# A change to a kernel

A Trainium2 kernel in raw Bass. Each change is traced through the code before it is run; then its result is given, and at the end why.

## The inputs

From the reference program:

~~~python
kernel_name = 'mk_xattn_ffn_d1_seqx_r4_8d5bec'
~~~

The reference program's inputs, by name, type and shape:

~~~text
x: float32 [64, 128, 256]
ctx_768: float32 [64, 128, 192]
L0_xattn_Wq: float32 [256, 1024]
L0_xattn_Wk: float32 [192, 1024]
L0_xattn_Wv: float32 [192, 1024]
L0_xattn_Wo: float32 [1024, 256]
L0_xattn_bo: float32 [256]
L0_xattn_q_down: float32 [256, 32]
L0_xattn_q_up: float32 [32, 1024]
L0_xattn_q_alpha: float32 [1]
L0_xattn_k_down: float32 [192, 32]
L0_xattn_k_up: float32 [32, 1024]
L0_xattn_k_alpha: float32 [1]
L0_xattn_v_down: float32 [192, 32]
L0_xattn_v_up: float32 [32, 1024]
L0_xattn_v_alpha: float32 [1]
L0_xattn_o_down: float32 [1024, 32]
L0_xattn_o_up: float32 [32, 256]
L0_xattn_o_alpha: float32 [1]
L0_xattn_Wk_ipa: float32 [192, 1024]
L0_xattn_Wv_ipa: float32 [192, 1024]
L0_ffn_w1: float32 [1024, 256]
L0_ffn_conv_w: float32 [1024, 1, 3]
L0_ffn_conv_b: float32 [1024]
L0_ffn_w2: float32 [256, 1024]
~~~

## The kernel

This version passes the check below. Parts that the changes do not touch are left out, as marked.

~~~python
from contextlib import ExitStack
import concourse.bass as bass
from concourse import mybir
F32 = mybir.dt.float32
F32R = mybir.dt.float32r
BF16 = mybir.dt.bfloat16
ALU = mybir.AluOpType
ACT = mybir.ActivationFunctionType
AX = mybir.AxisListType
P = 128
SEQS, TOK, DM = 64, 128, 256
CD = 192
HEADS, DH = 16, 64
ID = HEADS * DH
RANK = 32
IPA = 4
ORG = TOK - IPA
HID = 1024
NB = 4
GROUPS = SEQS // NB
T = NB * TOK
PAIRS = HEADS // 2
QUADS = HEADS // 4
CHUNKS = QUADS * NB
HALVES = 2 * CHUNKS
CT = HID // P
LN_EPS = 1e-5
CLIP = 1e-5
MAGIC = 12582912.0
UNITS = 2 + 6 * QUADS
U_Q, U_K, U_V = (0, 3), (1, 4), (2, 5)
N_STATS, N_VAR, N_POW, N_NORM = 0, 2, 3, 5
N_XT = 8
N_CSPLIT = 10
N_KI = 6
N_Q, N_K, N_V = (10, 14), (11, 15), (13, 16)
N_QUAD = (0, 8, 16, 23)
M_X2 = (4, 6)
M_STATS = 7
M_POW, M_NORM = 8, 9
M_QT, M_BC1 = 12, 13
M_F1 = 14
M_TILE = (0, 1, 3, 4, 6, 7, 9, 10)
M_HMAX = M_F1 + M_TILE[-1] + 4
M_HT, M_BC2 = M_HMAX + 2, M_HMAX + 3
M_Q2 = M_HMAX + 4
M_F2 = (M_Q2 + 3, M_Q2 + 5)
Q2_DVE = len(range(0, CT, 3))
FINISH_HALVES = M_F2[1] + 2
class At:
    def __init__(self, off, reg=None, lo=None, hi=None):
        self.off, self.reg = off, reg
        self.lo, self.hi = (off, off) if reg is None else (lo, hi)
    def shift(self, k):
        return At(self.off + k, self.reg, self.lo + k, self.hi + k)
    def exists(self, first=0):
        return self.lo >= first and self.hi < GROUPS
    def count(self, per, k):
        return per * self.off + k if self.reg is None else self.reg * per + (per * self.off + k)
def chunk_at(g, s):
    return (g.shift(-1), s + CHUNKS) if s < 0 else (g, s)
def quad_at(n):
    return N_QUAD.index(n) if n in N_QUAD else None
def tile_at(n):
    return M_TILE.index(n) if n in M_TILE else -1
def need(eng, sem, value):
    if isinstance(value, int) and value <= 0:
        return
    eng.wait_ge(sem, value)
def run_groups(eng, steps):
    for g in (0, 1):
        for n in range(HALVES):
            steps(At(g), n)
    with eng.Fori(2, GROUPS - 1) as reg:
        for n in range(HALVES):
            steps(At(0, reg, 2, GROUPS - 2), n)
    for g in (GROUPS - 1, GROUPS, GROUPS + 1):
        for n in range(HALVES):
            steps(At(g), n)
def program(nc, x, ctxT, cipaT, Wq, Wk, Wv, Wo, bo, q_downT, q_up, k_downT, k_up, v_downT, v_up, o_downT, o_up,
            alphas, Wk_ipa, Wv_ipa, w1T, conv_w, conv_b, w2T, out):
    with ExitStack() as ctx:
        def sb(name, shape, dt=F32):
            return ctx.enter_context(nc.sbuf_tensor(name, shape, dt))
        def sem(name):
            return ctx.enter_context(nc.semaphore(name))
        WQ = [sb(f"WQ{i}", [P, 2, ID], F32R) for i in "hl"]
        WK = [sb(f"WK{i}", [P, ID], F32R) for i in "hl"]
        WKR = [sb(f"WKR{i}", [P, ID], F32R) for i in "hl"]
        WV = [sb(f"WV{i}", [P, ID], F32R) for i in "hl"]
        WVR = [sb(f"WVR{i}", [P, ID], F32R) for i in "hl"]
        WO = [sb(f"WO{i}", [P, PAIRS, DM], F32R) for i in "hl"]
        W1 = sb("W1", [P, 2, HID], BF16)
        W2 = sb("W2", [P, CT, DM], BF16)
        BO = sb("BO", [P, DM])
        CW = sb("CW", [P, CT, 3])
        CB = sb("CB", [P, CT])
        WD = sb("WD", [P, 2])
        IDF = sb("IDF", [P, P])
        IDB = sb("IDB", [P, P], BF16)
        ONES = sb("ONES", [P, P])
        HALF = sb("HALF", [P, NB])
        XIN = sb("XIN", [P, NB, DM])
        CRAW = sb("CRAW", [P, T])
        RRAW = sb("RRAW", [P, T])
        XT = [sb(f"XT{i}", [P, 2, T], F32R) for i in "hl"]
        CTH = [sb(f"CT{i}", [P, T], F32R) for i in "hl"]
        KI = sb("KI", [P, PAIRS, NB * IPA])
        CTR = sb("CTR", [P, T], F32R)
        QM = sb("QM", [P, PAIRS, 2, T])
        KT = sb("KT", [P, PAIRS, NB, TOK])
        V = sb("V", [P, NB, ID])
        SM = [sb(f"SM{i}", [P, 4, TOK]) for i in range(2)]
        PT = sb("PT", [P, 4, TOK])
        OT = [[sb(f"OT{i}{c}", [P, 2, TOK], F32R) for c in range(2)] for i in "hl"]
        MX = [sb(f"MX{i}", [P, 8]) for i in range(2)]
        SU = [sb(f"SU{i}", [P, 8]) for i in range(2)]
        RC = [sb(f"RC{i}", [P, 8]) for i in range(2)]
        XRES = sb("XRES", [P, NB, DM])
        X2 = sb("X2", [P, NB, DM])
        Q1T = sb("Q1T", [P, 2, T], BF16)
        BC = sb("BC", [P, T])
        GBS = sb("GBS", [P, 4, NB, TOK])
        GB = [GBS[:, i] for i in range(4)]
        H = sb("H", [P, CT, T])
        BS = [sb(f"BS{i}", [P, NB, 6]) for i in range(2)]
        MV = [sb(f"MV{i}", [P, NB, 2]) for i in range(2)]
        VE = [sb(f"VE{i}", [P, NB]) for i in range(2)]
        RS = [sb(f"RS{i}", [P, NB]) for i in range(2)]
        AM = [sb(f"AM{i}", [P, NB]) for i in range(2)]
        AR = [sb(f"AR{i}", [P, NB]) for i in range(2)]
        AS = [sb(f"AS{i}", [P, NB]) for i in range(2)]
        AD = [sb(f"AD{i}", [P, NB]) for i in range(2)]
        SMALL = sb("SMALL", [P, 8])
        IDLE = [sb(f"IDLE{i}", [P, QUADS + 1]) for i in range(2)]
# ... lines 136 to 138 left out
        OUTT = H[:, 0:NB, T // 2:T]
        DIAG, HM = GB[0], GB[1]
        PS = ctx.enter_context(nc.psum_tensor("PS", [P, 8, 512], F32))
        psS = PS[:, 0, :].rearrange("p (h k) -> p h k", h=4)
        psT = PS[:, 1, :].rearrange("p (h k) -> p h k", h=4)
        psO = PS[:, 2, 0:2 * TOK].rearrange("p (a k) -> p a k", a=2)
        psY = [PS[:, 3 + i, :].rearrange("p (b d) -> p b d", b=2) for i in range(2)]
        psU = [PS[:, 5 + i, :] for i in range(2)]
# ... lines 147 to 156 left out
        x_in, c_in = sem("x_in"), sem("c_in")
        ln1_stats, ln1_mv, ln1_var, ln1_rstd, ln1_done = (sem(n) for n in ("ln1_stats", "ln1_mv", "ln1_var", "ln1_rstd", "ln1_done"))
        unit_full = sem("unit_full")
        unit_free = [sem(f"unit_free{i}") for i in range(2)]
        xt_high = sem("xt_high")
        c_high, c_low, c_split = sem("c_high"), sem("c_low"), sem("c_split")
        ki_in = sem("ki_in")
        kipa_in = sem("kipa_in")
        vipa_in = [sem(f"vipa_in{q}") for q in range(QUADS)]
        s_full, max_done, sub_done, exp_done, sum_done, rec_done, p_done = (
            sem(n) for n in ("s_full", "max_done", "sub_done", "exp_done", "sum_done", "rec_done", "p_done"))
        t_full, pt_done, o_full, ot_high, ot_done, y_done = (
            sem(n) for n in ("t_full", "pt_done", "o_full", "ot_high", "ot_done", "y_done"))
        xres_in, xres_done, x2_done = sem("xres_in"), sem("xres_done"), sem("x2_done")
# ... lines 171 to 175 left out
        f1_full, g_done, t1_done, t2_done, t3_done, th_done, h_done = (
            sem(n) for n in ("f1_full", "g_done", "t1_done", "t2_done", "t3_done", "th_done", "h_done"))
# ... lines 178 to 182 left out
        vipa_dram = nc.dram_tensor("v_ipa_rows", [SEQS * IPA, ID], F32, kind="Internal").ap()
        kipa_dram = nc.dram_tensor("k_ipa_columns", [GROUPS, P, PAIRS * NB * IPA], F32, kind="Internal").ap()
# ... lines 185 to 209 left out
        DU_O = len(du)
        DU_N = DU_O + 4
# ... lines 212 to 218 left out
        def _(sp):
            def rows(t, r, src):
                return sp.dma_start(t[0:r, :], src)
# ... lines 222 to 245 left out
            def seqs(t, g):
                v = t.rearrange("(g b) t d -> g t b d", b=NB)
                return v[g.off if g.reg is None else g.reg + g.off]
            def project(g, n):
                if n == 0:
                    need(sp, unit_full, g.count(UNITS, 2 - UNITS))
                    sp.dma_start(XIN[:], seqs(x, g)).then_inc(x_in, 16)
                    need(sp, c_split, g.count(1, 0))
                    i = g.off if g.reg is None else g.reg + g.off
                    sp.dma_start(CRAW[:], ctxT[i][0:P, :]).then_inc(c_in, 16)
                    sp.dma_start(RRAW[0:64, :], ctxT[i][P:CD, :]).then_inc(c_in, 16)
                    sp.dma_start(RRAW[64:128, :], ctxT[i][P:CD, :]).then_inc(c_in, 16)
                if n == N_KI:
                    need(sp, kipa_in, g.count(QUADS, 0))
                    i = g.off if g.reg is None else g.reg + g.off
                    sp.dma_start(KI[:].rearrange("p k n -> p (k n)"), kipa_dram[i]).then_inc(ki_in, 16)
                q = quad_at(n - N_K[0])
                if q is not None:
                    need(sp, o_full, g.count(CHUNKS, 4 * q + NB - CHUNKS))
                    rows_of = vipa_dram.rearrange("(g b j) n -> g j b n", b=NB, j=IPA)
                    i = g.off if g.reg is None else g.reg + g.off
                    sp.dma_start(V[ORG:TOK, :, 256 * q:256 * q + 256],
                                 rows_of[i][:, :, 256 * q:256 * q + 256]).then_inc(vipa_in[q], 16)
            def attend(g, n):
                if n == 12 and g.exists():
                    need(sp, x2_done, g.count(2, 0))
                    sp.dma_start(XRES[:], seqs(x, g)).then_inc(xres_in, 16)
            def finish(g, n):
                if n == FINISH_HALVES - 1:
                    sp.wait_ge(fin_done, g.count(2, 2))
                    sp.dma_start(seqs(out, g), OUTT).then_inc(out_done, 16)
            for n in range(HALVES):
                project(At(0), n)
            def steps(g, n):
                attend(g, n)
                if g.exists():
                    project(g, n + HALVES)
                if g.shift(1).exists(1):
                    project(g.shift(1), n)
                if g.shift(-2).exists():
                    finish(g.shift(-2), n + HALVES)
                if g.shift(-1).exists():
                    finish(g.shift(-1), n)
# ... lines 289 to 291 left out
        def _(pe):
# ... lines 293 to 308 left out
            for i in range(12):
# ... lines 310 to 314 left out
                else:
                    a, c = divmod(i - PAIRS, 2)
                    mm(bank, ci_t[:, P * a:P * a + P], wvi_raw[:, 512 * c:512 * c + 512], start=True, stop=False)
                    mm(bank, cir_t[0:64, P * a:P * a + P], wvir_raw[0:64, 512 * c:512 * c + 512], start=False, stop=True).then_inc(kv_full, 1)
            def unit(g, u):
                need(pe, unit_free[u % 2], g.count(UNITS // 2, u // 2))
                return psU[u % 2]
            def project(g, n):
                if n in (N_XT, N_XT + 1):
                    k = n - N_XT
                    pe.wait_ge(ln1_done, g.count(1, 1))
                    bank = unit(g, k)
                    for b in range(NB):
                        m = pe.transpose(bank[:, TOK * b:TOK * b + TOK], XIN[:, b, P * k:P * k + P], IDF[:])
                    m.then_inc(unit_full, 1)
                for a in range(2):
                    q = quad_at(n - N_Q[a])
                    if q is not None:
                        tile = 2 * q + a
                        if tile == 0:
                            pe.wait_ge(unit_free[1], g.count(UNITS // 2, 1))
                        bank = unit(g, 2 + 6 * q + U_Q[a])
                        parts = [(w, xt, k) for k in range(2) for w, xt in ((0, 0), (0, 1), (1, 0))]
                        for i, (w, xt, k) in enumerate(parts):
                            m = mm(bank, WQ[w][:, k, P * tile:P * tile + P], XT[xt][:, k, :], start=(i == 0), stop=(i == 5))
                        m.then_inc(unit_full, 1)
                    q = quad_at(n - N_K[a])
                    if q is not None:
                        tile = slice(P * (2 * q + a), P * (2 * q + a) + P)
                        pe.wait_ge(c_split, g.count(1, 1))
                        bank = unit(g, 2 + 6 * q + U_K[a])
                        parts = [(WK[0], CTH[0]), (WK[0], CTH[1]), (WK[1], CTH[0]), (WKR[0], CTR), (WKR[1], CTR)]
                        for i, (w, c) in enumerate(parts):
                            m = mm(bank, w[:, tile], c[:], start=(i == 0), stop=(i == 4))
                        m.then_inc(unit_full, 1)
                    q = quad_at(n - N_V[a])
                    if q is not None:
                        bank = unit(g, 2 + 6 * q + U_V[a])
                        cols = slice(256 * q, 256 * q + 256)
                        parts = [(CTH[0], WV[0]), (CTH[1], WV[0]), (CTH[0], WV[1]), (CTR, WVR[0]), (CTR, WVR[1])]
                        for b in range(2):
                            tok = slice(TOK * (2 * a + b), TOK * (2 * a + b) + TOK)
                            for i, (c, w) in enumerate(parts):
                                m = mm(bank[:, 256 * b:256 * b + 256], c[:, tok], w[:, cols], start=(i == 0), stop=(i == 4))
                        m.then_inc(unit_full, 1)
            def attend(g, n):
                s, half = divmod(n, 2)
                if half == 0:
                    gc, c = chunk_at(g, s - 2)
                    if gc.exists():
                        pe.wait_ge(p_done, gc.count(CHUNKS, c + 1))
                        for h in range(4):
                            m = pe.transpose(psT[:, h, :], SM[c % 2][:, h, :], IDF[:])
                        m.then_inc(t_full, 1)
                    if g.exists():
                        q, b = divmod(s, NB)
                        if b == 0:
                            u = 2 + 6 * q
                            pe.wait_ge(unit_free[0], g.count(UNITS // 2, (u + U_K[1]) // 2 + 1))
                            pe.wait_ge(unit_free[1], g.count(UNITS // 2, (u + U_Q[1]) // 2 + 1))
                            pe.wait_ge(kipa_in, g.count(QUADS, q + 1))
                        need(pe, exp_done, g.count(CHUNKS, s))
                        for h in range(4):
                            m = mm(psS[:, h, :], QM[:, 2 * q + h // 2, h % 2, TOK * b:TOK * b + TOK],
                                   KT[:, 2 * q + h // 2, b, :], start=True, stop=True)
                        m.then_inc(s_full, 1)
                    gc, c = chunk_at(g, s - 3)
                    if gc.exists():
                        q, b = divmod(c, NB)
                        pe.wait_ge(ot_done, gc.count(CHUNKS, c + 1))
                        if q == 0 and b % 2 == 0:
                            need(pe, x2_done, gc.count(2, b // 2 - 1))
                        parts = [(ot, w, a) for ot, w in ((0, 0), (0, 1), (1, 0)) for a in range(2)]
                        for i, (ot, w, a) in enumerate(parts):
                            m = mm(psY[b // 2][:, b % 2, :], OT[ot][c % 2][:, a, :], WO[w][:, 2 * q + a, :],
                                   start=(q == 0 and i == 0 and b % 2 == 0), stop=(q == QUADS - 1 and i == 5),
                                   skip_group_check=True)
                        m.then_inc(y_done, 1)
                else:
                    gc, c = chunk_at(g, s - 2)
                    if gc.exists():
                        q, b = divmod(c, NB)
                        pe.wait_ge(pt_done, gc.count(CHUNKS, c + 1))
                        need(pe, ot_done, gc.count(CHUNKS, c))
                        if b == 0:
                            u = 2 + 6 * q
                            pe.wait_ge(unit_free[0], gc.count(UNITS // 2, (u + U_V[0]) // 2 + 1))
                            pe.wait_ge(unit_free[1], gc.count(UNITS // 2, (u + U_V[1]) // 2 + 1))
                            pe.wait_ge(vipa_in[q], gc.count(16, 16))
                        for h in range(4):
                            r = DH * (h % 2)
                            m = mm(psO[r:r + DH, h // 2, :], V[:, b, DH * (4 * q + h):DH * (4 * q + h) + DH],
                                   PT[:, h, :], start=True, stop=True)
                        m.then_inc(o_full, 1)
            def finish(g, n):
                if n == M_QT:
                    pe.wait_ge(q1_done, g.count(1, 1))
                    need(pe, fin_done, g.count(2, 0))
                    bank = psF.bitcast(BF16).rearrange("p (k b t) -> p k b t", k=2, b=NB)
                    for k in range(2):
                        for b in range(NB):
                            m = pe.transpose(bank[:, k, b, :], Q1[:, b, P * k:P * k + P], IDB[:])
                    m.then_inc(q1t_full, 1)
                if n == M_BC1:
                    pe.wait_ge(diag_done, g.count(2, 1))
                    pe.wait_ge(q1t_done, g.count(1, 1))
                    mm(psF, ONES[:], DIAG.rearrange("p b t -> p (b t)"), start=True, stop=True).then_inc(bc_full, 1)
                j = tile_at(n - M_F1)
                if 0 <= j < CT:
                    if j == 0:
                        pe.wait_ge(bc_done, g.count(2, 1))
                    else:
                        pe.wait_ge(g_done, g.count(CT, j))
                    for k in range(2):
                        m = mm(psF, W1[:, k, P * j:P * j + P], Q1T[:, k, :], start=(k == 0), stop=(k == 1))
                    m.then_inc(f1_full, 1)
                if n == M_HT:
                    pe.wait_ge(hm_done, g.count(NB, NB))
                    for b in range(NB):
                        m = pe.transpose(psF[:, TOK * b:TOK * b + TOK], HM[:, b, :], IDF[:])
                    m.then_inc(ht_full, 1)
                if n == M_BC2:
                    pe.wait_ge(diag_done, g.count(2, 2))
                    mm(psF, ONES[:], DIAG.rearrange("p b t -> p (b t)"), start=True, stop=True).then_inc(bc_full, 1)
                for c in range(2):
                    if n == M_F2[c]:
                        if c == 0:
                            pe.wait_ge(q2_done, g.count(CT, CT))
                        else:
                            pe.wait_ge(fin_done, g.count(2, 1))
                        for b in range(2):
                            tok = slice(TOK * (2 * c + b), TOK * (2 * c + b) + TOK)
                            for j in range(CT):
                                m = mm(psF[:, DM * b:DM * b + DM], Q2[j][:, tok], W2[:, j, :], start=(j == 0), stop=(j == CT - 1))
                        m.then_inc(f2_full, 1)
# ... lines 450 to 457 left out
            pe.wait_ge(wscale, 4)
            def steps(g, n):
                attend(g, n)
                if g.exists():
                    project(g, n + HALVES)
                if g.shift(1).exists(1):
                    project(g.shift(1), n)
                if g.shift(-2).exists():
                    finish(g.shift(-2), n + HALVES)
                if g.shift(-1).exists():
                    finish(g.shift(-1), n)
            run_groups(pe, steps)
        @block.scalar
        def _(act):
# ... lines 472 to 474 left out
            for i in range(12):
                act.wait_ge(kv_full, i + 1)
                bank = PS[:, 6 + i % 2, :]
                if i < PAIRS:
                    act.activation(ki_all[:, :, i, :], bank[:, 0:256].rearrange("p (g n) -> p g n", g=GROUPS), ACT.Identity).then_inc(kv_used, 1)
                else:
                    a, c = divmod(i - PAIRS, 2)
                    act.activation(vi_t[:, a, 512 * c:512 * c + 512], bank, ACT.Identity).then_inc(kv_used, 1)
            def project(g, n):
                if n in (N_XT, N_XT + 1):
                    k = n - N_XT
                    act.wait_ge(unit_full, g.count(UNITS, k + 1))
                    act.activation(XT[0][:, k, :], psU[k], ACT.Identity).then_inc(xt_high, 1)
                for a in range(2):
                    q = quad_at(n - N_Q[a] - 1)
                    if q is not None:
                        u = 2 + 6 * q + U_Q[a]
                        act.wait_ge(unit_full, g.count(UNITS, u + 1))
                        act.activation(QM[0:64, 2 * q + a, 0, :], psU[u % 2][0:64, :], ACT.Identity)
                        act.activation(QM[64:128, 2 * q + a, 1, :], psU[u % 2][64:128, :], ACT.Identity).then_inc(unit_free[u % 2], 1)
                    q = quad_at(n - N_K[a] - 1)
                    if q is not None:
                        u = 2 + 6 * q + U_K[a]
                        act.wait_ge(unit_full, g.count(UNITS, u + 1))
                        act.activation(KT[:, 2 * q + a, :, 0:ORG], psU[u % 2].rearrange("p (b t) -> p b t", b=NB)[:, :, 0:ORG],
                                       ACT.Identity).then_inc(unit_free[u % 2], 1)
            def attend(g, n, half_of):
                s = n // 2
                gc, c = chunk_at(g, s - 2)
                if half_of == "pt" and gc.exists():
                    act.wait_ge(t_full, gc.count(CHUNKS, c + 1))
                    act.activation(PT[:], psT, ACT.Identity).then_inc(pt_done, 1)
                if half_of == "ot" and gc.exists():
                    act.wait_ge(o_full, gc.count(CHUNKS, c + 1))
                    act.activation(OT[0][c % 2][:], psO, ACT.Identity).then_inc(ot_high, 1)
                if half_of == "exp" and g.exists():
                    act.wait_ge(sub_done, g.count(CHUNKS, s + 1))
                    for h in range(4):
                        act.activation(SM[s % 2][:, h, 0:ORG], psS[:, h, 0:ORG], ACT.Exp, bias=MX[s % 2][:, h:h + 1],
                                       accum_out=SU[s % 2][:, h:h + 1])
                    act.activation(SM[s % 2][:, :, ORG:TOK], SM[s % 2][:, :, ORG:TOK], ACT.Exp).then_inc(exp_done, 1)
            def finish(g, n):
                if n == M_QT + 1:
                    act.wait_ge(q1t_full, g.count(1, 1))
                    act.activation(Q1T[:].rearrange("p k t -> p (k t)"), psF.bitcast(BF16), ACT.Identity).then_inc(q1t_done, 1)
                for c, m in enumerate((M_BC1 + 1, M_BC2 + 1)):
                    if n == m:
                        act.wait_ge(bc_full, g.count(2, c + 1))
                        if c == 0:
                            need(act, q2_done, g.count(CT, 0))
                        else:
                            act.wait_ge(g_done, g.count(CT, CT))
                        act.activation(BC[:], psF, ACT.Identity).then_inc(bc_done, 1)
                j = tile_at(n - M_F1 - 1)
                if 0 <= j < CT:
                    act.wait_ge(g_done, g.count(CT, j + 1))
                    if j < NB:
                        need(act, out_done, g.count(16, 0))
                    act.activation(H[:, j, :].rearrange("p (b t) -> p b t", b=NB), GB[j % 4], ACT.Identity,
                                   bias=CB[:, j:j + 1], scale=CW[:, j, 1:2]).then_inc(t1_done, 1)
                j = tile_at(n - M_F1 - 3)
                if 0 <= j < CT:
                    act.wait_ge(t3_done, g.count(CT, j + 1))
                    act.activation(GB[j % 4], H[:, j, :].rearrange("p (b t) -> p b t", b=NB), ACT.Tanh,
                                   scale=0.5).then_inc(th_done, 1)
# ... lines 540 to 544 left out
            def steps(g, n):
                if n % 2 == 0:
                    attend(g, n, "pt")
                if g.exists():
                    project(g, n + HALVES)
                if g.shift(1).exists(1):
                    project(g.shift(1), n)
                if g.shift(-2).exists():
                    finish(g.shift(-2), n + HALVES)
                if g.shift(-1).exists():
                    finish(g.shift(-1), n)
                attend(g, n, "ot" if n % 2 else "exp")
            run_groups(act, steps)
        @block.vector
        def _(dve):
# ... lines 560 to 570 left out
            def low_part(i):
                raw, high, lo_, factor = splits[i]
                dve.wait_ge(w_high, i + 1)
                dve.scalar_tensor_tensor(out=lo_, in0=raw, scalar=factor, in1=high.bitcast(F32),
                                         op0=ALU.mult, op1=ALU.subtract).then_inc(w_low, 1)
# ... lines 576 to 611 left out
            def stats(g, i, src, b):
                dve.bn_stats(BS[i][:, b, :], src[:, b, :])
            def variance(g, i, stats_sem, mv_sem, var_sem):
                dve.wait_ge(stats_sem, g.count(1, 1))
                dve.memset(IDLE[0][:, i:i + 1], 0.0)
                for b in range(NB):
                    m = dve.bn_aggr(MV[i][:, b, :], BS[i][:, b, :])
                m.then_inc(mv_sem, 1)
                dve.wait_ge(mv_sem, g.count(1, 1))
                dve.tensor_scalar(VE[i][:], MV[i][:, :, 1], LN_EPS, None, ALU.add).then_inc(var_sem, 1)
            def normalise(i, dst, src):
                for b in range(NB):
                    m = dve.tensor_scalar(dst[:, b, :], src[:, b, :], MV[i][:, b, 0:1], RS[i][:, b:b + 1],
                                          ALU.subtract, ALU.mult)
                return m
# ... lines 627 to 639 left out
            def project(g, n):
                if n in (N_STATS, N_STATS + 1):
                    if n == N_STATS:
                        dve.wait_ge(x_in, g.count(16, 16))
                    for b in range(2 * (n - N_STATS), 2 * (n - N_STATS) + 2):
                        m = dve.bn_stats(BS[0][:, b, :], XIN[:, b, :])
                    if n == N_STATS + 1:
                        m.then_inc(ln1_stats, 1)
                if n == N_VAR:
                    variance(g, 0, ln1_stats, ln1_mv, ln1_var)
                if n == N_NORM:
                    dve.wait_ge(ln1_rstd, g.count(1, 1))
                    normalise(0, XIN, XIN).then_inc(ln1_done, 1)
                if n in (N_XT + 1, N_XT + 2):
                    k = n - N_XT - 1
                    dve.wait_ge(unit_full, g.count(UNITS, k + 1))
                    dve.wait_ge(xt_high, g.count(2, k + 1))
                    dve.tensor_tensor(XT[1][:, k, :], psU[k], XT[0][:, k, :].bitcast(F32), ALU.subtract).then_inc(unit_free[k], 1)
                for a in range(2):
                    q = quad_at(n - N_V[a] - 1)
                    if q is not None:
                        u = 2 + 6 * q + U_V[a]
                        dve.wait_ge(unit_full, g.count(UNITS, u + 1))
                        dve.tensor_copy(V[0:ORG, 2 * a:2 * a + 2, 256 * q:256 * q + 256],
                                        psU[u % 2][0:ORG, :].rearrange("p (b n) -> p b n", b=2)).then_inc(unit_free[u % 2], 1)
            def attend_low(g, s):
                gc, c = chunk_at(g, s - 2)
                if gc.exists():
                    dve.wait_ge(ot_high, gc.count(CHUNKS, c + 1))
                    dve.tensor_tensor(OT[1][c % 2][:], psO, OT[0][c % 2][:].bitcast(F32), ALU.subtract).then_inc(ot_done, 1)
            def attend(g, s):
                gc, c = chunk_at(g, s - 1)
                if g.exists():
                    dve.wait_ge(s_full, g.count(CHUNKS, s + 1))
                    dve.tensor_reduce(MX[s % 2][:, 4:8], psS[:, :, ORG:TOK], AX.X, ALU.max, negate=True).then_inc(max_done, 1)
                    dve.tensor_reduce(MX[s % 2][:, 0:4], psS[:, :, 0:ORG], AX.X, ALU.max, negate=True)
                if gc.exists():
                    dve.wait_ge(exp_done, gc.count(CHUNKS, c + 1))
                    dve.tensor_reduce(SU[c % 2][:, 4:8], SM[c % 2][:, :, ORG:TOK], AX.X, ALU.add).then_inc(sum_done, 1)
                if g.exists():
                    dve.wait_ge(max_done, g.count(CHUNKS, s + 1))
                    dve.tensor_tensor(SM[s % 2][:, :, ORG:TOK], psS[:, :, ORG:TOK],
                                      MX[s % 2][:, 4:8].unsqueeze(2).broadcast_to([P, 4, IPA]), ALU.add).then_inc(sub_done, 1)
                if gc.exists():
                    dve.wait_ge(sum_done, gc.count(CHUNKS, c + 1))
                    dve.reciprocal(RC[c % 2][:], SU[c % 2][:]).then_inc(rec_done, 1)
            def finish(g, n):
# ... lines 687 to 710 left out
                if n == M_NORM + 1:
# ... lines 712 to 715 left out
                    m.then_inc(q1_scaled, 1)
                    dve.wait_ge(q1_scaled, g.count(1, 1))
                    dve.tensor_scalar(Q1, XN2, MAGIC, None, ALU.subtract).then_inc(q1_done, 1)
                j = tile_at(n - M_F1 - 3)
                if 0 <= j < CT:
                    dve.wait_ge(th_done, g.count(CT, j + 1))
                    y = H[:, j, :].rearrange("p (b t) -> p b t", b=NB)
                    dve.scalar_tensor_tensor(out=y, in0=GB[j % 4], scalar=1.0, in1=y, op0=ALU.add, op1=ALU.mult).then_inc(h_done, 1)
                j = tile_at(n - M_F1 - 2)
                if 0 <= j < CT:
                    dve.wait_ge(t2_done, g.count(CT, j + 1))
                    y = H[:, j, :].rearrange("p (b t) -> p b t", b=NB)
                    dve.scalar_tensor_tensor(out=y[:, :, 0:TOK - 1], in0=GB[j % 4][:, :, 1:TOK], scalar=CW[:, j, 2:3],
                                              in1=y[:, :, 0:TOK - 1], op0=ALU.mult, op1=ALU.add).then_inc(t3_done, 1)
                j = tile_at(n - M_F1 - 1)
                if 0 <= j < CT:
# ... lines 732 to 736 left out
                if 0 <= j < CT:
# ... lines 738 to 740 left out
                    if j >= 4:
                        dve.wait_ge(h_done, g.count(CT, j - 3))
                    dve.tensor_tensor(GB[j % 4].rearrange("p b t -> p (b t)"), psF, BC[:], ALU.mult).then_inc(g_done, 1)
                if n in (M_HMAX, M_HMAX + 1):
                    if n == M_HMAX:
                        dve.wait_ge(h_done, g.count(CT, CT))
                    for b in range(2 * (n - M_HMAX), 2 * (n - M_HMAX) + 2):
                        dve.tensor_reduce(HM[:, b, :], H[:, :, TOK * b:TOK * b + TOK].rearrange("p j t -> p t j"), AX.X, ALU.max,
                                          apply_absolute_value=True).then_inc(hm_done, 1)
                if n == M_HT:
                    dve.wait_ge(ht_full, g.count(1, 1))
# ... lines 752 to 769 left out
            def steps(g, n):
                if n % 2 == 0:
                    attend(g, n // 2)
                else:
                    attend_low(g, n // 2)
                if g.shift(-2).exists():
                    finish(g.shift(-2), n + HALVES)
                if g.exists():
                    project(g, n + HALVES)
                if g.shift(1).exists(1):
                    project(g.shift(1), n)
                if g.shift(-1).exists():
                    finish(g.shift(-1), n)
            run_groups(dve, steps)
        @block.gpsimd
        def _(pool):
# ... lines 786 to 792 left out
            def carrier(g, i):
                if g.reg is not None:
                    pool.tensor_tensor(IDLE[1][:, i:i + 1], HALF[:, 0:1], HALF[:, 0:1], ALU.add)
            def project(g, n):
                if n == N_POW:
                    pool.wait_ge(ln1_var, g.count(1, 1))
                    pool.tensor_tensor(RS[0][:], VE[0][:], HALF[:], ALU.pow).then_inc(ln1_rstd, 1)
                if n == N_CSPLIT:
                    pool.wait_ge(c_in, g.count(48, 48))
                    need(pool, unit_full, g.count(UNITS, 0))
                    carrier(g, QUADS)
                    pool.tensor_copy(CTH[0][:], CRAW[:])
                    pool.tensor_copy(CTR[:], RRAW[:]).then_inc(c_high, 1)
                    pool.wait_ge(c_high, g.count(1, 1))
                    pool.tensor_tensor(CTH[1][:], CRAW[:], CTH[0][:].bitcast(F32), ALU.subtract).then_inc(c_low, 1)
                    pool.wait_ge(c_low, g.count(1, 1))
                    pool.tensor_tensor(CTR[64:128, :], RRAW[64:128, :], CTR[64:128, :].bitcast(F32), ALU.subtract).then_inc(c_split, 1)
                    pool.wait_ge(c_split, g.count(1, 1))
                q = quad_at(n - N_V[0])
                if q is not None:
                    pool.wait_ge(ki_in, g.count(16, 16))
                    need(pool, s_full, g.count(CHUNKS, 4 * q + NB - CHUNKS))
                    carrier(g, q)
                    for a in range(2 * q, 2 * q + 2):
                        m = pool.tensor_copy(KT[:, a, :, ORG:TOK], KI[:, a, :].rearrange("p (b j) -> p b j", b=NB))
                    m.then_inc(kipa_in, 1)
            def attend(g, n):
                s, half = divmod(n, 2)
                gc, c = chunk_at(g, s - 1)
                if half == 1 and gc.exists():
                    pool.wait_ge(rec_done, gc.count(CHUNKS, c + 1))
                    for i, part in enumerate((SM[c % 2][:, :, 0:ORG], SM[c % 2][:, :, ORG:TOK])):
                        shape = [P, 4, (ORG, IPA)[i]]
                        m = pool.tensor_tensor(part, part, RC[c % 2][:, 4 * i:4 * i + 4].unsqueeze(2).broadcast_to(shape), ALU.mult)
                    m.then_inc(p_done, 1)
                if n in (16, 18, 20, 22) and g.exists():
                    b = (n - 16) // 2
                    pool.wait_ge(xres_in, g.count(16, 16))
                    pool.tensor_tensor(XRES[:, b, :], XRES[:, b, :], BO[:], ALU.add).then_inc(xres_done, 1)
            def finish(g, n):
                if n == M_POW:
                    pool.wait_ge(ln2_var, g.count(1, 1))
                    pool.tensor_tensor(RS[1][:], VE[1][:], HALF[:], ALU.pow).then_inc(ln2_rstd, 1)
                for j in range(CT):
                    if n == M_Q2 + j // 3 and j % 3:
                        pool.wait_ge(bc_done, g.count(2, 2))
                        if j >= 4:
                            pool.wait_ge(q2_done, g.count(CT, j - 3))
                        pool.tensor_tensor(GB[j % 4].rearrange("p b t -> p (b t)"), H[:, j, :], BC[:], ALU.mult).then_inc(q2_scaled[1], 1)
# ... lines 842 to 844 left out
                    pool.wait_ge(ipa_out, 32)
                    pool.wait_ge(wscale, 4)
                project(At(0), n)
            def steps(g, n):
                attend(g, n)
                if g.exists():
                    project(g, n + HALVES)
                if g.shift(-2).exists():
                    finish(g.shift(-2), n + HALVES)
                if g.shift(1).exists(1):
                    project(g.shift(1), n)
                if g.shift(-1).exists():
                    finish(g.shift(-1), n)
            run_groups(pool, steps)
def kernel(**inputs):
    import numpy as np
    import concourse.bacc as bacc
    from concourse.bass_utils import run_bass_kernel_spmd
    a = {k: np.asarray(v) for k, v in inputs.items()}
    w = {k.removeprefix("L0_xattn_").removeprefix("L0_ffn_"): v for k, v in a.items()}
    ctx = w["ctx_768"]
    arrays = {
        "x": w["x"],
        "ctxT": ctx.reshape(GROUPS, NB, TOK, CD).transpose(0, 3, 1, 2).reshape(GROUPS, CD, T),
        "cipaT": ctx[:, ORG:, :].transpose(2, 0, 1).reshape(CD, SEQS * IPA),
        "Wq": w["Wq"], "Wk": w["Wk"], "Wv": w["Wv"], "Wo": w["Wo"], "bo": w["bo"].reshape(1, DM),
        "q_downT": w["q_down"].T, "q_up": w["q_up"], "k_downT": w["k_down"].T, "k_up": w["k_up"],
        "v_downT": w["v_down"].T, "v_up": w["v_up"], "o_downT": w["o_down"].T, "o_up": w["o_up"],
        "alphas": np.concatenate([w["q_alpha"], w["k_alpha"], w["v_alpha"], w["o_alpha"]]).reshape(1, 4),
        "Wk_ipa": w["Wk_ipa"], "Wv_ipa": w["Wv_ipa"],
        "w1T": w["w1"].T, "conv_w": w["conv_w"].reshape(CT, P, 3).transpose(1, 0, 2), "conv_b": w["conv_b"].reshape(CT, P).T, "w2T": w["w2"].T,
    }
    nc = bacc.Bacc("TRN2", target_bir_lowering=False, num_devices=1)
    feeds, args = {}, []
    for name, v in arrays.items():
        v = np.ascontiguousarray(v)
        feeds[f"in_{name}"] = v
        args.append(nc.dram_tensor(f"in_{name}", v.shape, mybir.dt.from_np(v.dtype), kind="ExternalInput").ap())
    args.append(nc.dram_tensor("out_y", (SEQS, TOK, DM), F32, kind="ExternalOutput").ap())
    program(nc, *args)
    r = run_bass_kernel_spmd(nc, [feeds], core_ids=[0])
    return r.results[0]["out_y"]
~~~

## The check

Each version is built for the chip and then run in the instruction-level simulator with its race detector on. The run must end, and the outputs must be finite and agree with the reference within bounds. A version can fail by a data race, a semaphore race, a deadlock, NaN or inf, wrong values, a read of memory that it has not written, or a refusal by the build. The simulator fills memory that was never written with NaN and refuses most reads of bytes that still belong to an earlier tile.

## Change 1, to the kernel above

~~~diff
--- before.py
+++ after.py
@@ -31,19 +31,19 @@
 U_Q, U_K, U_V = (0, 3), (1, 4), (2, 5)
 N_STATS, N_VAR, N_POW, N_NORM = 0, 2, 3, 5
 N_XT = 8
-N_CSPLIT = 10
+N_CSPLIT = 8
 N_KI = 6
 N_Q, N_K, N_V = (10, 14), (11, 15), (13, 16)
 N_QUAD = (0, 8, 16, 23)
-M_X2 = (4, 6)
+M_X2 = (5, 7)
 M_STATS = 7
-M_POW, M_NORM = 8, 9
+M_POW, M_NORM = 9, 10
 M_QT, M_BC1 = 12, 13
 M_F1 = 14
 M_TILE = (0, 1, 3, 4, 6, 7, 9, 10)
 M_HMAX = M_F1 + M_TILE[-1] + 4
-M_HT, M_BC2 = M_HMAX + 2, M_HMAX + 3
-M_Q2 = M_HMAX + 4
+M_HT, M_BC2 = M_HMAX + 2, M_HMAX + 4
+M_Q2 = M_HMAX + 5
 M_F2 = (M_Q2 + 3, M_Q2 + 5)
 Q2_DVE = len(range(0, CT, 3))
 FINISH_HALVES = M_F2[1] + 2
@@ -159,7 +159,8 @@
         unit_full = sem("unit_full")
         unit_free = [sem(f"unit_free{i}") for i in range(2)]
         xt_high = sem("xt_high")
-        c_high, c_low, c_split = sem("c_high"), sem("c_low"), sem("c_split")
+        c_high = sem("c_high")
+        c_split = sem("c_split")
         ki_in = sem("ki_in")
         kipa_in = sem("kipa_in")
         vipa_in = [sem(f"vipa_in{q}") for q in range(QUADS)]
@@ -250,7 +251,7 @@
                 if n == 0:
                     need(sp, unit_full, g.count(UNITS, 2 - UNITS))
                     sp.dma_start(XIN[:], seqs(x, g)).then_inc(x_in, 16)
-                    need(sp, c_split, g.count(1, 0))
+                    need(sp, c_split, g.count(2, 0))
                     i = g.off if g.reg is None else g.reg + g.off
                     sp.dma_start(CRAW[:], ctxT[i][0:P, :]).then_inc(c_in, 16)
                     sp.dma_start(RRAW[0:64, :], ctxT[i][P:CD, :]).then_inc(c_in, 16)
@@ -320,13 +321,13 @@
                 need(pe, unit_free[u % 2], g.count(UNITS // 2, u // 2))
                 return psU[u % 2]
             def project(g, n):
-                if n in (N_XT, N_XT + 1):
-                    k = n - N_XT
+                if n == N_XT:
                     pe.wait_ge(ln1_done, g.count(1, 1))
-                    bank = unit(g, k)
-                    for b in range(NB):
-                        m = pe.transpose(bank[:, TOK * b:TOK * b + TOK], XIN[:, b, P * k:P * k + P], IDF[:])
-                    m.then_inc(unit_full, 1)
+                    for k in range(2):
+                        bank = unit(g, k)
+                        for b in range(NB):
+                            m = pe.transpose(bank[:, TOK * b:TOK * b + TOK], XIN[:, b, P * k:P * k + P], IDF[:])
+                        m.then_inc(unit_full, 1)
                 for a in range(2):
                     q = quad_at(n - N_Q[a])
                     if q is not None:
@@ -341,7 +342,7 @@
                     q = quad_at(n - N_K[a])
                     if q is not None:
                         tile = slice(P * (2 * q + a), P * (2 * q + a) + P)
-                        pe.wait_ge(c_split, g.count(1, 1))
+                        pe.wait_ge(c_split, g.count(2, 2))
                         bank = unit(g, 2 + 6 * q + U_K[a])
                         parts = [(WK[0], CTH[0]), (WK[0], CTH[1]), (WK[1], CTH[0]), (WKR[0], CTR), (WKR[1], CTR)]
                         for i, (w, c) in enumerate(parts):
@@ -360,6 +361,21 @@
             def attend(g, n):
                 s, half = divmod(n, 2)
                 if half == 0:
+                    gc, c = chunk_at(g, s - 3)
+                    if gc.exists():
+                        q, b = divmod(c, NB)
+                        pe.wait_ge(pt_done, gc.count(CHUNKS, c + 1))
+                        need(pe, ot_done, gc.count(CHUNKS, c))
+                        if b == 0:
+                            u = 2 + 6 * q
+                            pe.wait_ge(unit_free[0], gc.count(UNITS // 2, (u + U_V[0]) // 2 + 1))
+                            pe.wait_ge(unit_free[1], gc.count(UNITS // 2, (u + U_V[1]) // 2 + 1))
+                            pe.wait_ge(vipa_in[q], gc.count(16, 16))
+                        for h in range(4):
+                            r = DH * (h % 2)
+                            m = mm(psO[r:r + DH, h // 2, :], V[:, b, DH * (4 * q + h):DH * (4 * q + h) + DH],
+                                   PT[:, h, :], start=True, stop=True)
+                        m.then_inc(o_full, 1)
                     gc, c = chunk_at(g, s - 2)
                     if gc.exists():
                         pe.wait_ge(p_done, gc.count(CHUNKS, c + 1))
@@ -378,7 +394,10 @@
                             m = mm(psS[:, h, :], QM[:, 2 * q + h // 2, h % 2, TOK * b:TOK * b + TOK],
                                    KT[:, 2 * q + h // 2, b, :], start=True, stop=True)
                         m.then_inc(s_full, 1)
-                    gc, c = chunk_at(g, s - 3)
+            def attend_out(g, n):
+                s, half = divmod(n, 2)
+                if half == 0:
+                    gc, c = chunk_at(g, s - 4)
                     if gc.exists():
                         q, b = divmod(c, NB)
                         pe.wait_ge(ot_done, gc.count(CHUNKS, c + 1))
@@ -390,22 +409,6 @@
                                    start=(q == 0 and i == 0 and b % 2 == 0), stop=(q == QUADS - 1 and i == 5),
                                    skip_group_check=True)
                         m.then_inc(y_done, 1)
-                else:
-                    gc, c = chunk_at(g, s - 2)
-                    if gc.exists():
-                        q, b = divmod(c, NB)
-                        pe.wait_ge(pt_done, gc.count(CHUNKS, c + 1))
-                        need(pe, ot_done, gc.count(CHUNKS, c))
-                        if b == 0:
-                            u = 2 + 6 * q
-                            pe.wait_ge(unit_free[0], gc.count(UNITS // 2, (u + U_V[0]) // 2 + 1))
-                            pe.wait_ge(unit_free[1], gc.count(UNITS // 2, (u + U_V[1]) // 2 + 1))
-                            pe.wait_ge(vipa_in[q], gc.count(16, 16))
-                        for h in range(4):
-                            r = DH * (h % 2)
-                            m = mm(psO[r:r + DH, h // 2, :], V[:, b, DH * (4 * q + h):DH * (4 * q + h) + DH],
-                                   PT[:, h, :], start=True, stop=True)
-                        m.then_inc(o_full, 1)
             def finish(g, n):
                 if n == M_QT:
                     pe.wait_ge(q1_done, g.count(1, 1))
@@ -458,6 +461,7 @@
             pe.wait_ge(wscale, 4)
             def steps(g, n):
                 attend(g, n)
+                attend_out(g, n)
                 if g.exists():
                     project(g, n + HALVES)
                 if g.shift(1).exists(1):
@@ -481,10 +485,15 @@
                     a, c = divmod(i - PAIRS, 2)
                     act.activation(vi_t[:, a, 512 * c:512 * c + 512], bank, ACT.Identity).then_inc(kv_used, 1)
             def project(g, n):
-                if n in (N_XT, N_XT + 1):
-                    k = n - N_XT
-                    act.wait_ge(unit_full, g.count(UNITS, k + 1))
-                    act.activation(XT[0][:, k, :], psU[k], ACT.Identity).then_inc(xt_high, 1)
+                if n == N_CSPLIT:
+                    act.wait_ge(c_in, g.count(48, 48))
+                    need(act, unit_full, g.count(UNITS, 0))
+                    act.activation(CTH[0][:], CRAW[:], ACT.Identity)
+                    act.activation(CTR[:], RRAW[:], ACT.Identity).then_inc(c_high, 1)
+                if n == N_XT:
+                    for k in range(2):
+                        act.wait_ge(unit_full, g.count(UNITS, k + 1))
+                        act.activation(XT[0][:, k, :], psU[k], ACT.Identity).then_inc(xt_high, 1)
                 for a in range(2):
                     q = quad_at(n - N_Q[a] - 1)
                     if q is not None:
@@ -498,12 +507,19 @@
                         act.wait_ge(unit_full, g.count(UNITS, u + 1))
                         act.activation(KT[:, 2 * q + a, :, 0:ORG], psU[u % 2].rearrange("p (b t) -> p b t", b=NB)[:, :, 0:ORG],
                                        ACT.Identity).then_inc(unit_free[u % 2], 1)
+                q = quad_at(n - N_V[1] - 1)
+                if q is not None:
+                    u = 2 + 6 * q + U_V[1]
+                    act.wait_ge(unit_full, g.count(UNITS, u + 1))
+                    act.activation(V[0:ORG, 2:4, 256 * q:256 * q + 256],
+                                   psU[u % 2][0:ORG, :].rearrange("p (b n) -> p b n", b=2), ACT.Identity).then_inc(unit_free[u % 2], 1)
             def attend(g, n, half_of):
                 s = n // 2
                 gc, c = chunk_at(g, s - 2)
                 if half_of == "pt" and gc.exists():
                     act.wait_ge(t_full, gc.count(CHUNKS, c + 1))
                     act.activation(PT[:], psT, ACT.Identity).then_inc(pt_done, 1)
+                gc, c = chunk_at(g, s - 3)
                 if half_of == "ot" and gc.exists():
                     act.wait_ge(o_full, gc.count(CHUNKS, c + 1))
                     act.activation(OT[0][c % 2][:], psO, ACT.Identity).then_inc(ot_high, 1)
@@ -545,6 +561,7 @@
             def steps(g, n):
                 if n % 2 == 0:
                     attend(g, n, "pt")
+                    attend(g, n, "ot")
                 if g.exists():
                     project(g, n + HALVES)
                 if g.shift(1).exists(1):
@@ -553,7 +570,8 @@
                     finish(g.shift(-2), n + HALVES)
                 if g.shift(-1).exists():
                     finish(g.shift(-1), n)
-                attend(g, n, "ot" if n % 2 else "exp")
+                if n % 2 == 0:
+                    attend(g, n, "exp")
             run_groups(act, steps)
         @block.vector
         def _(dve):
@@ -650,20 +668,21 @@
                 if n == N_NORM:
                     dve.wait_ge(ln1_rstd, g.count(1, 1))
                     normalise(0, XIN, XIN).then_inc(ln1_done, 1)
-                if n in (N_XT + 1, N_XT + 2):
-                    k = n - N_XT - 1
-                    dve.wait_ge(unit_full, g.count(UNITS, k + 1))
-                    dve.wait_ge(xt_high, g.count(2, k + 1))
-                    dve.tensor_tensor(XT[1][:, k, :], psU[k], XT[0][:, k, :].bitcast(F32), ALU.subtract).then_inc(unit_free[k], 1)
-                for a in range(2):
-                    q = quad_at(n - N_V[a] - 1)
-                    if q is not None:
-                        u = 2 + 6 * q + U_V[a]
-                        dve.wait_ge(unit_full, g.count(UNITS, u + 1))
-                        dve.tensor_copy(V[0:ORG, 2 * a:2 * a + 2, 256 * q:256 * q + 256],
-                                        psU[u % 2][0:ORG, :].rearrange("p (b n) -> p b n", b=2)).then_inc(unit_free[u % 2], 1)
+                if n == N_CSPLIT:
+                    dve.wait_ge(c_high, g.count(1, 1))
+                    dve.tensor_tensor(CTR[64:128, :], RRAW[64:128, :], CTR[64:128, :].bitcast(F32), ALU.subtract).then_inc(c_split, 1)
+                if n == N_XT + 1:
+                    for k in range(2):
+                        dve.wait_ge(xt_high, g.count(2, k + 1))
+                        dve.tensor_tensor(XT[1][:, k, :], psU[k], XT[0][:, k, :].bitcast(F32), ALU.subtract).then_inc(unit_free[k], 1)
+                q = quad_at(n - N_V[0] - 1)
+                if q is not None:
+                    u = 2 + 6 * q + U_V[0]
+                    dve.wait_ge(unit_full, g.count(UNITS, u + 1))
+                    dve.tensor_copy(V[0:ORG, 0:2, 256 * q:256 * q + 256],
+                                    psU[u % 2][0:ORG, :].rearrange("p (b n) -> p b n", b=2)).then_inc(unit_free[u % 2], 1)
             def attend_low(g, s):
-                gc, c = chunk_at(g, s - 2)
+                gc, c = chunk_at(g, s - 3)
                 if gc.exists():
                     dve.wait_ge(ot_high, gc.count(CHUNKS, c + 1))
                     dve.tensor_tensor(OT[1][c % 2][:], psO, OT[0][c % 2][:].bitcast(F32), ALU.subtract).then_inc(ot_done, 1)
@@ -716,11 +735,6 @@
                     m.then_inc(q1_scaled, 1)
                     dve.wait_ge(q1_scaled, g.count(1, 1))
                     dve.tensor_scalar(Q1, XN2, MAGIC, None, ALU.subtract).then_inc(q1_done, 1)
-                j = tile_at(n - M_F1 - 3)
-                if 0 <= j < CT:
-                    dve.wait_ge(th_done, g.count(CT, j + 1))
-                    y = H[:, j, :].rearrange("p (b t) -> p b t", b=NB)
-                    dve.scalar_tensor_tensor(out=y, in0=GB[j % 4], scalar=1.0, in1=y, op0=ALU.add, op1=ALU.mult).then_inc(h_done, 1)
                 j = tile_at(n - M_F1 - 2)
                 if 0 <= j < CT:
                     dve.wait_ge(t2_done, g.count(CT, j + 1))
@@ -741,6 +755,11 @@
                     if j >= 4:
                         dve.wait_ge(h_done, g.count(CT, j - 3))
                     dve.tensor_tensor(GB[j % 4].rearrange("p b t -> p (b t)"), psF, BC[:], ALU.mult).then_inc(g_done, 1)
+                j = tile_at(n - M_F1 - 3)
+                if 0 <= j < CT:
+                    dve.wait_ge(th_done, g.count(CT, j + 1))
+                    y = H[:, j, :].rearrange("p (b t) -> p b t", b=NB)
+                    dve.scalar_tensor_tensor(out=y, in0=GB[j % 4], scalar=1.0, in1=y, op0=ALU.add, op1=ALU.mult).then_inc(h_done, 1)
                 if n in (M_HMAX, M_HMAX + 1):
                     if n == M_HMAX:
                         dve.wait_ge(h_done, g.count(CT, CT))
@@ -770,7 +789,6 @@
             def steps(g, n):
                 if n % 2 == 0:
                     attend(g, n // 2)
-                else:
                     attend_low(g, n // 2)
                 if g.shift(-2).exists():
                     finish(g.shift(-2), n + HALVES)
@@ -798,16 +816,8 @@
                     pool.wait_ge(ln1_var, g.count(1, 1))
                     pool.tensor_tensor(RS[0][:], VE[0][:], HALF[:], ALU.pow).then_inc(ln1_rstd, 1)
                 if n == N_CSPLIT:
-                    pool.wait_ge(c_in, g.count(48, 48))
-                    need(pool, unit_full, g.count(UNITS, 0))
-                    carrier(g, QUADS)
-                    pool.tensor_copy(CTH[0][:], CRAW[:])
-                    pool.tensor_copy(CTR[:], RRAW[:]).then_inc(c_high, 1)
                     pool.wait_ge(c_high, g.count(1, 1))
-                    pool.tensor_tensor(CTH[1][:], CRAW[:], CTH[0][:].bitcast(F32), ALU.subtract).then_inc(c_low, 1)
-                    pool.wait_ge(c_low, g.count(1, 1))
-                    pool.tensor_tensor(CTR[64:128, :], RRAW[64:128, :], CTR[64:128, :].bitcast(F32), ALU.subtract).then_inc(c_split, 1)
-                    pool.wait_ge(c_split, g.count(1, 1))
+                    pool.tensor_tensor(CTH[1][:], CRAW[:], CTH[0][:].bitcast(F32), ALU.subtract).then_inc(c_split, 1)
                 q = quad_at(n - N_V[0])
                 if q is not None:
                     pool.wait_ge(ki_in, g.count(16, 16))
@@ -819,16 +829,12 @@
             def attend(g, n):
                 s, half = divmod(n, 2)
                 gc, c = chunk_at(g, s - 1)
-                if half == 1 and gc.exists():
+                if half == 0 and gc.exists():
                     pool.wait_ge(rec_done, gc.count(CHUNKS, c + 1))
                     for i, part in enumerate((SM[c % 2][:, :, 0:ORG], SM[c % 2][:, :, ORG:TOK])):
                         shape = [P, 4, (ORG, IPA)[i]]
                         m = pool.tensor_tensor(part, part, RC[c % 2][:, 4 * i:4 * i + 4].unsqueeze(2).broadcast_to(shape), ALU.mult)
                     m.then_inc(p_done, 1)
-                if n in (16, 18, 20, 22) and g.exists():
-                    b = (n - 16) // 2
-                    pool.wait_ge(xres_in, g.count(16, 16))
-                    pool.tensor_tensor(XRES[:, b, :], XRES[:, b, :], BO[:], ALU.add).then_inc(xres_done, 1)
             def finish(g, n):
                 if n == M_POW:
                     pool.wait_ge(ln2_var, g.count(1, 1))
@@ -845,8 +851,12 @@
                     pool.wait_ge(ipa_out, 32)
                     pool.wait_ge(wscale, 4)
                 project(At(0), n)
+            def residual(g, n):
+                if n in (16, 18, 20, 22) and g.exists():
+                    b = (n - 16) // 2
+                    pool.wait_ge(xres_in, g.count(16, 16))
+                    pool.tensor_tensor(XRES[:, b, :], XRES[:, b, :], BO[:], ALU.add).then_inc(xres_done, 1)
             def steps(g, n):
-                attend(g, n)
                 if g.exists():
                     project(g, n + HALVES)
                 if g.shift(-2).exists():
@@ -855,6 +865,8 @@
                     project(g.shift(1), n)
                 if g.shift(-1).exists():
                     finish(g.shift(-1), n)
+                residual(g, n)
+                attend(g, n)
             run_groups(pool, steps)
 def kernel(**inputs):
     import numpy as np
~~~

### Trace

1. Hunks, in order.
- Constants: N_CSPLIT 10→8, M_X2 (5,7), M_POW/M_NORM 9/10, M_BC2 and M_Q2 one later. Derived: M_HMAX 28, M_HT 30, M_BC2 32, M_Q2 33, M_F2 (36,38), FINISH_HALVES 40.
- Semaphores: `c_low` removed, `c_split` counts two per group; SP and PE waits follow.
- PE: both XT transposes at n=8; PV moves to chunk s-3 at even halves, first in `attend`; output projection moves to `attend_out`, chunk s-4.
- ACT: takes CTH[0]/CTR rounding, both XT copies, V1 evacuation (psU[1]), "ot" at chunk s-3.
- DVE: takes the CTR low part; XT[1] both at n=9, without `unit_full`; keeps V0; tile op h moves below g; `attend_low` goes even.
- Pool: keeps only CTH[1]; normalisation moves to the end of even halves; `residual` split out.

2. Context split, data. SP writes CRAW/RRAW after `need(sp, c_split, g.count(2, 0))`, 2g. ACT waits `c_in` 48(g+1) and `unit_full` 26g, so all PE reads of the previous CTH/CTR are done. It writes CTH[0], then CTR with `.then_inc(c_high, 1)`. The Trainium skill calls the ACT queue strict FIFO, and the second write carries the increment, covering the first. DVE and Pool each wait `c_high` g+1 and increment `c_split`. DVE rewrites CTR[64:128], Pool writes CTH[1]; these are disjoint buffers. PE waits 2g+2, which needs both.

3. Can two increments from one engine meet `c_split` 2g+2? For g=0, DVE's second increment needs `c_high` 2, hence `c_in` 96, hence SP past `c_split` 2, which needs Pool's first. The count is unambiguous; middle and last groups repeat the argument. Both inputs of the DVE subtraction start at partition 64, and ACT already writes F32R in XT[0]. The removed `carrier(g, QUADS)` wrote only an IDLE column that no printed line reads.

4. XT. DVE lost `dve.wait_ge(unit_full, ...)`. ACT waits `unit_full` 26g+k+1 before each copy and increments `xt_high`; DVE waits 2g+k+1. PE's write is thus ordered before DVE's read through ACT, as are earlier Q matmuls before XT[1] is overwritten. ACT reads psU[0] before `xt_high` releases DVE to that bank; while DVE reads bank 5, ACT reads bank 6. Tile 0 still waits `unit_free[1]` 13g+1 and, through `unit`, `unit_free[0]` 13g+1.

5. V evacuation. V1 units are 7,13,19,25, all odd, bank psU[1]; V0 units 4,10,16,22, bank psU[0]. ACT's `.then_inc(unit_free[u % 2], 1)` replaces DVE's. Bank 1 receives units 1 (DVE), 3,5,7,... (ACT), each gated by PE's `unit` wait, so increments remain ordered. Unit 25 is issued at n=39 (step 7 of its own group's steps) and freed by ACT at n=40, step 8, in `project(g, n + HALVES)`, which ACT runs before the CSPLIT of the next group. No cycle forms with PE's step-8 XT.

6. Is V overwritten before the later PV has read it? Chunk 3 PV is now s=6, n=12; quad 0's next V0 unit is n=13. Chunk 7: n=20 against 21. Chunk 11: 28 against 29. Chunk 15: s=18, next group's n=4, against n=36-32=4. PE `steps` runs `attend` before `project`, so PV 15 comes first. MATMULs complete in program order by the Trainium skill's PSUM page, so `unit_full` covers PV. SP's vipa DMA waits `o_full` itself: its step 2 waits PE step 4, and no PE wait up to step 4 needs a later SP step, since quad 3's vipa is wanted at chunk 12, n=30.

7. Attention buffers. PE order at s is PV s-3, transpose s-2, QK s, output s-4.
- psT: PV waits `pt_done` for s-3 before transpose s-2 overwrites it.
- PT: ACT's copy s-2 waits `t_full`, which follows PV s-3.
- psO: PV waits `ot_done` s-3, so chunk s-4 was read by DVE.
- OT[c%2]: chunk s-3 replaces s-5, whose output matmul ran at step s-1 and precedes the PV behind `o_full`.
- SM[s%2]: DVE's add waits `s_full` s+1, after transpose s-2.
- RC: two chunks later `s_full` implies the transpose that waited on Pool's `p_done`.

8. Deadlock at s=4, n=8. PE needs `pt_done` 2 (ACT step 6), `p_done` 3 (Pool step 6 end), `exp_done` 4 (ACT step 6 end), `ot_done` 1 for output (DVE step 6). ACT then gets t_full/o_full and serves "ot"; DVE's reductions get `s_full`; `attend_low` gets `ot_high`. DVE and Pool next wait `c_high`, which ACT issues after pt/ot without needing them. ACT's XT needs PE step 8, whose `ln1_done` came at step 5. ACT's exp needs DVE's add, already past. At the start (s<3) missing chunks are skipped; at g=16, s=0..3 reach group 15's chunks 12..15 through `chunk_at`.

9. psY. Chunk 13 is projected at next n=2, chunk 15 at n=6; M_X2 is 5 and 7. Chunk 0 writes psY[0] at n=8, waiting `x2_done` 2g-1; chunk 2 at n=12 waits 2g. The start flag still hits b=0 and b=2 of quad 0 first. The preceding group's second-half finishes at steps 5 and 7 precede finish(-1) in DVE's step order, matching the shifted M_X2. The body of X2, stats and final output is partly left out.

10. FFN tail. With h below g: does g's `h_done` wait for an h later in the same step? Tiles start 0,1,3,4,6,7,9,10; g of j=4 at 6 needs h 0 at 3; j=5 at 7 needs 4; j=6 at 9 needs 6; j=7 at 10 needs 7. All are earlier steps. h of tile 7 falls at 27, before HMAX 28. ACT copies BC2 at 33, Pool starts Q2 at 33, F2 at 36. Pool now holds p_done behind Q2 at step 2 (j=4,5 wait `q2_done` 1,2); the producing DVE lines are left out, so no cycle can be shown there.

11. Pool order. KIPA at n=13 waits `s_full` 16g+4, met by n=6; quad 3, step 4, needs chunk 15 of n=30. Residual waits `xres_in`, loaded at n=12. None waits for the p_done that follows in the same step.

12. Setup. ACT now writes CTH[0]/CTR in the first group, where Pool formerly did. The aliases and ACT's own setup waits are left out; no fault follows from printed lines.

13. Forecast: pass. The riskiest new access is V of quad 3 being refilled while PV of chunk 15 shares step n=4; `attend(g, n)` ahead of `project(g, n + HALVES)` on PE closes it. Remaining doubt lies in the setup aliases and the unseen finish lines.

Verdict before the run: it passes the check (chance of passing: 71 in 100).

### Result

The version passed the check.

## Why change 1 passed

A near version failed with a data race:

~~~text
RaceCondition: Serialization hazard (Pool instruction with Q7 core 4 reading SBUF partitions 64-79 then Pool instruction with Q7 core 0 reading SBUF partitions 64-79): the earlier instruction is Pool instruction #29 and engine Pool is only synchronized with Pool instructions through #27 when the current instruction issues; two Q7 cores both reading, or both writing, the same 16 SBUF partitions at the same time can corrupt data and hang the Pool engine (seen on trn2 hardware). Make the Pool engine wait for the earlier instruction's completion before it issues the current one.
Earlier instruction:
[cut]
~~~

From that version to this one (the hunks that bear on the fault; 3 others are left out):

~~~diff
--- before.py
+++ after.py
@@ -668,4 +669,7 @@
                     dve.wait_ge(ln1_rstd, g.count(1, 1))
                     normalise(0, XIN, XIN).then_inc(ln1_done, 1)
+                if n == N_CSPLIT:
+                    dve.wait_ge(c_high, g.count(1, 1))
+                    dve.tensor_tensor(CTR[64:128, :], RRAW[64:128, :], CTR[64:128, :].bitcast(F32), ALU.subtract).then_inc(c_split, 1)
                 if n == N_XT + 1:
                     for k in range(2):
@@ -814,9 +818,5 @@
                 if n == N_CSPLIT:
                     pool.wait_ge(c_high, g.count(1, 1))
-                    pool.tensor_tensor(CTH[1][:], CRAW[:], CTH[0][:].bitcast(F32), ALU.subtract).then_inc(c_low, 1)
-                if n == N_CSPLIT + 1:
-                    pool.wait_ge(c_low, g.count(1, 1))
-                    pool.tensor_tensor(CTR[64:128, :], RRAW[64:128, :], CTR[64:128, :].bitcast(F32), ALU.subtract).then_inc(c_split, 1)
-                    pool.wait_ge(c_split, g.count(1, 1))
+                    pool.tensor_tensor(CTH[1][:], CRAW[:], CTH[0][:].bitcast(F32), ALU.subtract).then_inc(c_split, 1)
                 q = quad_at(n - N_V[0])
                 if q is not None:
~~~

The easiest place to break is the subtraction into `CTR[64:128, :]`, whose operands start at partition 64. The deciding rule comes from the message: two Q7 cores must not both read, or both write, the same 16 partitions at once, unless Pool has waited for the earlier instruction. Cores count from the operand's start, so partitions 64-79 belong to core 4 in a full-height instruction and to core 0 in one starting at 64.

The near version kept `pool.tensor_tensor(CTR[64:128, :], ...)` at `N_CSPLIT + 1`, behind `pool.wait_ge(c_low, g.count(1, 1))`. That wait covers no Pool instruction later than the `CTH[1]` subtraction. In steps of group 0, n=8, `attend` then issues two full-height multiplies before n=9. This fits the message: likely #27 is the `CTH[1]` subtraction and #29 the second multiply. The numbering cannot be recounted, because Pool setup lines are left out.

The passing version gives that subtraction to DVE, `dve.wait_ge(c_high, g.count(1, 1))` then `.then_inc(c_split, 1)`, so every printed Pool operand starts at partition 0. PE waits `g.count(2, 2)` for both producers. In the kernel before the change, the `c_low` wait stood directly after the subtraction it covered, with no Pool instruction between, and a `c_split` wait followed. Chip behaviour: not run.

The trace in hindsight. The forecast was right. Steps 2 and 3 decided most of it: both `c_split` producers and the unambiguous 2g+2 count. The trace never asked which Q7 core serves partition 64 in Pool's old subtraction, the hazard that moving it to DVE removes; step 13 ranked the V refill as riskiest instead. Steps 9, 10 and 12 rested partly on left-out lines: the X2 and final-output body, the `q2_done` producers and the tile index of g, and the setup aliases. The pass settles those doubts for the simulator only.

To carry over. When a change moves or separates Pool instructions whose operands start at different partitions, check that Pool waits for the last differently started instruction before it, not merely for the data producer.
